# A change to a kernel

A Trainium2 kernel in raw Bass. Each change is traced through the code before it is run; then its result is given, and at the end why.

## The inputs

The reference program's inputs, by name, type and shape:

~~~text
L0_attn_x: float32 [16, 256, 128]
L0_attn_W: float32 [128, 384]
L0_ffn_router_w: float32 [8, 128]
L0_ffn_rg: float32 [8, 128, 512]
L0_ffn_ru: float32 [8, 128, 512]
L0_ffn_rd: float32 [8, 512, 128]
L0_ffn_sg: float32 [128, 1024]
L0_ffn_su: float32 [128, 1024]
L0_ffn_sd: float32 [1024, 128]
L1_attn_in_proj_weight: float32 [384, 128]
L1_attn_in_proj_bias: float32 [384]
L1_attn_out_proj_weight: float32 [128, 128]
L1_attn_out_proj_bias: float32 [128]
L1_ffn_w_red: float32 [128, 16]
L1_ffn_wg: float32 [8, 16]
L1_ffn_w1: float32 [8, 128, 512]
L1_ffn_b1: float32 [8, 512]
L1_ffn_w2: float32 [8, 512, 128]
L1_ffn_b2: float32 [8, 128]
~~~

## The kernel

This version passes the check below. Parts that the changes do not touch are left out, as marked.

~~~python
from contextlib import ExitStack
import numpy as np
import concourse.bass as bass
import concourse.mybir as mybir
F32 = mybir.dt.float32
BF16 = mybir.dt.bfloat16
I32 = mybir.dt.int32
U32 = mybir.dt.uint32
ALU = mybir.AluOpType
ACT = mybir.ActivationFunctionType
AX = mybir.AxisListType.X
P = 128
BATCH, SEQ, D = 16, 256, 128
T = BATCH * SEQ
NT = T // P
QT = SEQ // P
LN_EPS = 1e-5
NEG = -9e15
E0, I0, IS0 = 8, 512, 1024
CAP = 5 * T // 4 // E0
CT = CAP // P
SLOTS = E0 * CAP
HALF = CAP // 2
RMS_EPS = float(np.finfo(np.float32).eps)
GT = 4
NG = NT // GT
BIG = 3e38
NH, HD = 16, 8
SLOPES = [float(np.float32(2.0 ** (-0.5 * (i + 1)))) for i in range(NH)]
MAX_BIAS = 8.0
PARTS = 3
TILE = 32
HG = P // TILE
KROWS = PARTS * PARTS * HD
LIN = KROWS
MROW = LIN + 2 * PARTS
KALL = MROW + PARTS
FULL = 2
CLAMPED = 9
RING = 4
PR = 3 * HG
QK_SCALE = float(HD) ** -0.5
E1, I1, GD = 8, 512, 16
TILES = NT + E1 - 1
ROW = D + 4
XR = 8
ID_ROW = D + 1
NO_TOKEN = 1 << 20
W_ALL = 2 * I1 + I1 // P + D
EXP_LAG = 25
COMBINE_0, COMBINE_1, STATS, VARIANCE, NORM, TURN, HT, QKV, QK_COPY, VALUES = -42, -41, -39, -38, -33, -30, -29, -26, -25, -19
SPLIT_MAX_0, SPLIT_MAX_1, TURN_MAX, COPY_MAX = NH + 1, NH + 2, NH + 4, NH + 5
FACTOR, WEIGH, KEEP = EXP_LAG + 2, EXP_LAG + 5, EXP_LAG + 6
BACK = NH - 1 + WEIGH + 2
TURN_0, DIVIDE_0, TURN_1, DIVIDE_1 = BACK, BACK + 1, BACK + 3, BACK + 6
TURN_OUT, COPY_OUT, OUT = BACK + 8, BACK + 9, BACK + 11
RESIDUAL, RESIDUAL_STATS, RESIDUAL_VARIANCE = BACK + 13, BACK + 15, BACK + 20
ROOT, PARTS_QK, OUTPUT_BIAS, ROOT_5 = VARIANCE + 1, QK_COPY + 1, NORM + 13, BACK + 21
NORM_5, TURN_5, COPY_5, ROUTER_5, LOGITS_5 = BACK + 24, BACK + 26, BACK + 27, BACK + 29, BACK + 30
FIRST_SLOT, LAST_SLOT = COMBINE_0, NH * (BATCH - 1) + LOGITS_5 + 1
def bf16_parts(value):
    parts, rest = [], np.float32(value)
    for _ in range(PARTS):
        bits = int(np.array(rest, np.float32).view(np.uint32))
        bits = (bits + 0x7FFF + ((bits >> 16) & 1)) & 0xFFFF0000
        part = np.array(bits, np.uint32).view(np.float32)
        parts.append(float(part))
        rest = np.float32(rest - part)
    return parts
SLOPE_PARTS = [bf16_parts(s) for s in SLOPES]
BIAS_PARTS = [len([v for v in SLOPE_PARTS[h] if v]) for h in range(FULL)]
STRIP = [sum(BIAS_PARTS[:h]) for h in range(FULL)]
FACTORS = CLAMPED - FULL
def capped_from(h, k):
    return min((P * k + int(MAX_BIAS / SLOPES[h]) + 1) // 2 * 2, SEQ)
def factors_to(n):
    c, h = divmod(n, NH)
    return FACTORS * c + min(max(h + 1 - FULL, 0), FACTORS)
def batch_at(slot, offset):
    c, r = divmod(slot - offset, NH)
    return c if r == 0 and 0 <= c < BATCH else None
def head_at(slot, offset):
    n = slot - offset
    return n if 0 <= n < NH * BATCH else None
def alive(b, n):
    return not isinstance(b, int) or 0 <= b < n
def pipelined(eng, step, n, lag, peel=2, places=2, ahead=0):
    for b in range(peel):
        step(b, b % places)
    with eng.Fori(peel // places, (n - ahead) // places) as i:
        for k in range(places):
            step(places * i + k, k)
    for b in range(n - ahead, n + lag):
        step(b, b % places)
def build(nc, t):
    ctx = ExitStack()
    with ctx:
        _build(nc, t, ctx)
def _build(nc, t, ctx):
    def sb(name, shape, dt=F32):
        return ctx.enter_context(nc.sbuf_tensor(name, shape, dt))
    def sem(name):
        return ctx.enter_context(nc.semaphore(name))
    bank = [ctx.enter_context(nc.psum_tensor(f"bank{n}", [P, 512], F32)) for n in range(8)]
# ... lines 105 to 151 left out
    ARENA = 37040
    arena = sb("arena", [P, ARENA])
    used = [0]
    def carve(shape, dt=F32):
        n = int(np.prod(shape[1:])) * (2 if dt == BF16 else 4) // 4
        a = arena[:, used[0]:used[0] + n]
        used[0] += n
        assert used[0] <= ARENA, used
        if dt != F32:
            a = a.bitcast(dt)
        if len(shape) > 2:
            names = "abcde"[:len(shape) - 1]
            a = a.rearrange(f"p ({' '.join(names)}) -> p {' '.join(names)}",
                            **{n: m for n, m in zip(names[1:], shape[2:])})
        return a
    hidden = carve([P, 2, IS0 // P, GT * P])
    after_hidden, used[0] = used[0], 0
    wqkv = carve([P, 3 * D])
    keep = carve([P, QT, SEQ])
# ... lines 171 to 183 left out
    probsT = carve([P, QT, SEQ])
    used[0] = max(used[0], after_hidden)
    xf = carve([P, NT, D])
    xfT = carve([P, T])
    h4 = carve([P, 2, GT, D])
    xf_tile = carve([P, 2, GT * P])
    w_router = carve([P, E0])
    w_sg = carve([P, IS0])
    w_su = carve([P, IS0])
    w_sd = carve([P, IS0 // P, D])
    sil = carve([P, 2, GT * P])
    w_eg = carve([P, 2, I0])
    w_eu = carve([P, 2, I0])
    w_ed = carve([P, 2, I0 // P, D])
    xg = carve([P, 2, CT, ID_ROW])
    xgT = carve([P, 2, CAP])
    eo = carve([P, 2, CT, D])
    r_rms = carve([P, NT])
    rk = [carve([P, NT, 2]) for _ in range(4)]
    send_rows = carve([P, 4, 2, ID_ROW])
    send_slot = sb("send_slot", [P, 4, 2], U32)
    after_routed = used[0]
    used[0] = 0
    qs = carve([P, RING, NH, SEQ], BF16)
    ks = carve([P, RING, NH, SEQ], BF16)
    given = carve([P, 2, 2 * QT, D])
    bn3 = carve([P, 2, QT, 6])
    mv = carve([P, 2, QT, 3])
    rstd3 = carve([P, 2, QT])
    h3 = carve([P, 2, QT, D])
    hT3 = carve([P, SEQ])
    qkf = carve([P, 2, SEQ])
    part = carve([P, 2, PARTS, SEQ], BF16)
    v3 = carve([P, RING, QT, NH, TILE])
    biased = [rt[k].rearrange("p t e -> p (t e)") for k in range(4)]
    nmax3 = carve([P, 2, QT, NH])
    max_rest = carve([P, QT, NH])
    max_part = carve([P, QT, PARTS, NH], BF16)
    max_rows = carve([P, 2, SEQ], BF16)
    oTu = carve([P, NH // HG, SEQ])
    rinv3 = carve([P, QT, NH])
    o3 = carve([P, QT, D])
    oT3 = carve([P, SEQ])
    prT3 = carve([P, PR, QT, SEQ])
    bn5 = carve([P, 2, QT, 6])
    mv5 = carve([P, 2, QT, 2])
    h5 = carve([P, 2, QT, D])
    h5T = carve([P, SEQ])
    used[0] = max(used[0], after_routed)
    strip_a = carve([P, sum(BIAS_PARTS[:FULL]), SEQ + P], BF16)
    factor = carve([P, FACTORS, SEQ])
    rel = carve([P, SEQ + P])
    bias_f = carve([P, SEQ + P])
    bias_r = carve([P, SEQ + P])
    q_row = carve([P, SEQ], BF16)
    k_row = carve([P, SEQ], BF16)
    one_row = carve([P, SEQ], BF16)
    slope_rows = carve([P, SEQ], BF16)
    used[0] = 0
    w_all = carve([P, E1, W_ALL])
    w_own = carve([P, 4, W_ALL])
    xr = carve([P, XR, ROW])
    hj = carve([P, 2, D])
    hjT = carve([P, 2, P])
    gj = carve([P, 2, I1 // P, P])
    yj = carve([P, 2, D])
    rj = carve([P, 2, D])
    XC = 4
    x_in = [sem(f"x_in{c}") for c in range(XC)]
    w_in = sem("w_in")
    const_zero = sem("const_zero")
    const_done = sem("const_done")
    stats_done = sem("stats_done")
    var_done = sem("var_done")
    rstd_done = sem("rstd_done")
    dve_chain = sem("dve_chain")
    ln_done = sem("ln_done")
    wqk_mm = sem("wqk_mm")
    wqk_done = sem("wqk_done")
    tr_done = sem("tr_done")
    hT_done = sem("hT_done")
    qk_mm = sem("qk_mm")
    v_mm = sem("v_mm")
    qk_done = sem("qk_done")
    v_done = sem("v_done")
    s_mm = sem("s_mm")
    s_read = sem("s_read")
    mask_a = sem("mask_a")
    mask_done = sem("mask_done")
    exp_done = sem("exp_done")
# ... lines 274 to 318 left out
    tr3 = sem("tr3")
    hT3_done = sem("hT3_done")
    qk3_mm = sem("qk3_mm")
    v3_mm = sem("v3_mm")
    qk3_done = sem("qk3_done")
    v3_done = sem("v3_done")
    split = sem("split")
    parts_done = sem("parts_done")
    parts_out = [sem(f"parts_out{k}") for k in range(2)]
    qk3_in = [sem(f"qk3_in{k}") for k in range(RING)]
    strip_step = sem("strip_step")
    slope_set = sem("slope_set")
    slope_in = sem("slope_in")
    rows_set = sem("rows_set")
    factor_set = sem("factor_set")
    factored = sem("factored")
    rows_in = sem("rows_in")
    max_split = sem("max_split")
# ... lines 337 to 342 left out
    max3_done = sem("max3_done")
    exp3_done = sem("exp3_done")
    pv3_mm = sem("pv3_mm")
    po_copied = sem("po_copied")
    ob_tr = sem("ob_tr")
    rinv3_done = sem("rinv3_done")
# ... lines 349 to 386 left out
    xg_dram = nc.dram_tensor("xg_rows", (SLOTS + 2 * T, ID_ROW), F32).ap()
    back_dram = nc.dram_tensor("back_rows", (2 * T, D), F32).ap()
    sorted_dram = nc.dram_tensor("sorted_rows", (TILES * P, ROW), F32).ap()
    out_rows = t["out"].rearrange("b s d -> (b s) d")
    part_dram = nc.dram_tensor("qk_parts", (2, 2, PARTS, P, SEQ), BF16).ap()
    def wait_apart(eng, *waits):
        for s, v in waits:
            eng.wait_ge(s, v)
            eng.sem_inc(waits_met, 1)
    block = ctx.enter_context(nc.Block())
    def psum_T(p):
        return bank[0][:, 256 * p:256 * p + 256]
    def psum_V(p):
        return bank[2][:, 256 * p:256 * p + 256]
    @block.sync
    def _(sp):
# ... lines 403 to 424 left out
        def load_weights(e, p):
            if alive(e - 2, E0):
                sp.wait_ge(down_mm, NG + e - 1)
            sp.dma_start(w_eg[:, p], t["L0_ffn_rg"][bass.ds(e, 1)].rearrange("a d f -> d (a f)")).then_inc(ew_in[p], 16)
            sp.dma_start(w_eu[:, p], t["L0_ffn_ru"][bass.ds(e, 1)].rearrange("a d f -> d (a f)")).then_inc(ew_in[p], 16)
            sp.dma_start(w_ed[:, p], t["L0_ffn_rd"][bass.ds(e, 1)].rearrange("a (c f) d -> f (a c) d", f=P)).then_inc(ew_in[p], 16)
        def load_expert(e, p):
            if alive(e, E0):
                if alive(e - 2, E0):
                    sp.wait_ge(xg_tr, e - 1)
                    sp.wait_ge(back_rows_done, e - 1)
                sp.dma_start(xg[:, p], xg_dram[bass.ds(CAP * e, CAP)].rearrange("(j p) d -> p j d", p=P)).then_inc(xg_in[p], 16)
                if not isinstance(e, int) or e >= 2:
                    load_weights(e, p)
# ... lines 439 to 443 left out
        def replicate(c):
            wait_apart(sp, (parts_done, c + 1), *([(qk3_in[(c - 2) % RING], 192 * ((c - 2) // RING + 1))] if c >= 2 else []))
            sp.dma_start(part_dram[c % 2].rearrange("w a p t -> p (w a) t"), part.rearrange("p w a t -> p (w a) t")).then_inc(parts_out[c % 2], 16)
            wait_apart(sp, (parts_out[c % 2], 16 * (c // 2 + 1)), *([(st3_mm, NH * (c - RING + 1))] if c >= RING else []))
            rows = part_dram[c % 2].rearrange("w a (d h) t -> w (a d) h t", d=HD)
            for a in range(PARTS):
                r = PARTS * HD * a
                sp.dma_start(ks[r:r + PARTS * HD, c % RING], rows[1]).then_inc(qk3_in[c % RING], 16)
                for k in range(PARTS):
                    sp.dma_start(qs[r + HD * k:r + HD * k + HD, c % RING], rows[0, HD * a:HD * a + HD]).then_inc(qk3_in[c % RING], 16)
        def load_given(c):
            if c >= 2:
                wait_apart(sp, (comb_done, c - 1))
            sp.dma_start(given[:, c % 2].rearrange("p (u k) d -> p u (k d)", u=QT),
                         back_dram[2 * SEQ * c:2 * SEQ * (c + 1)].rearrange("(u p k) d -> p u (k d)", u=QT, p=P)).then_inc(given_in[c % 2], 16)
        def send_max(c):
            wait_apart(sp, (max_rows_done, c + 1))
            sp.dma_start(qs[MROW:KALL, c % RING], max_rows[0:PARTS * NH, c % 2]).then_inc(max_in[c % 2], 16)
        for k in range(2):
            sp.wait_ge(eo_out[k], 16 * CT * E0 // 2)
        load_given(0)
        load_given(1)
        sp.wait_ge(rows_set, 1)
        for r in range(RING):
            for dst, first, src in ((qs, LIN, q_row), (qs, LIN + PARTS, slope_rows), (ks, LIN, slope_rows),
                                    (ks, LIN + PARTS, k_row), (ks, MROW, one_row)):
# ... lines 470 to 472 left out
        load_given(3)
        sp.wait_ge(rows_in, 16 * 5 * RING)
        replicate(1)
        for c in range(BATCH):
# ... lines 477 to 486 left out
        def sorted_rows(j, p):
            if alive(j - XR, TILES):
                sp.wait_ge(rj_done, j - XR + 1)
            sp.dma_start(xr[:, p], sorted_dram[bass.ds(P * j, P)]).then_inc(xr_in[p], 16)
# ... lines 491 to 495 left out
    def _(pool):
# ... lines 497 to 504 left out
        def rsqrt(n):
            pool.wait_ge(var_done, n + 1)
            nc.gpsimd.tensor_tensor(rstd[:], var[:], minus_half[:], ALU.pow).then_inc(rstd_done, 1)
# ... lines 508 to 541 left out
        def keep_rows(g, p):
            wait_apart(pool, (h4_done, g + 1))
            nc.gpsimd.tensor_copy(xf[:, bass.ds(GT * g, GT), :], h4[:, p]).then_inc(xf_done, 1)
# ... lines 545 to 565 left out
        def strip(ins):
            strip_steps[0] += 1
            ins.then_inc(strip_step, 1)
            wait_apart(pool, (strip_step, strip_steps[0]))
        def bias_strips():
            pool.wait_ge(slope_in, 16)
            strip(nc.gpsimd.iota(rel, pattern=[[1, SEQ + P]], base=-P, channel_multiplier=-1, allow_small_or_imprecise_dtypes=True))
            for h in range(FULL):
                parts, n = [strip_a[:, STRIP[h] + a, :] for a in range(BIAS_PARTS[h])], BIAS_PARTS[h]
                strip(nc.gpsimd.tensor_scalar(bias_f, rel, SLOPES[h], MAX_BIAS, ALU.mult, ALU.min))
                strip(nc.gpsimd.tensor_copy(parts[0], bias_f))
                if n == PARTS:
                    strip(nc.gpsimd.tensor_tensor(bias_r, bias_f, parts[0], ALU.subtract))
                    strip(nc.gpsimd.tensor_copy(parts[1], bias_r))
                    strip(nc.gpsimd.tensor_tensor(parts[2], bias_r, parts[1], ALU.subtract))
            for h in range(FULL, CLAMPED):
                f = factor[:, h - FULL, :]
                strip(nc.gpsimd.tensor_scalar(f, rel[:, P:P + SEQ], -SLOPES[h], MAX_BIAS, ALU.mult, ALU.add))
                strip(nc.gpsimd.tensor_scalar(f, f, 0.0, None, ALU.min))
            n = PARTS * NH
            strip(nc.gpsimd.memset(one_row[0:n], 1.0))
            strip(nc.gpsimd.iota(rel[0:n, 0:SEQ], pattern=[[1, SEQ]], base=0, channel_multiplier=0, allow_small_or_imprecise_dtypes=True))
            strip(nc.gpsimd.tensor_copy(q_row[0:n], rel[0:n, 0:SEQ]))
            strip(nc.gpsimd.tensor_scalar(k_row[0:n], rel[0:n, 0:SEQ], -1.0, None, ALU.mult))
            nc.gpsimd.tensor_scalar(slope_rows[0:n], one_row[0:n], slope_col[:, 0:1], None, ALU.mult).then_inc(rows_set, 1)
        bias_strips()
        def places(e):
            pool.wait_ge(xg_in[e % 2], 16 * (e // 2 + 1))
            nc.gpsimd.tensor_copy(back_row[:, e, :, 0], xg[:, e % 2, :, D]).then_inc(back_rows_done, 1)
        def give_back(e):
            p = e % 2
            wait_apart(pool, (back_rows_done, e + 1), (down_read, NG + e + 1))
            for j in range(CT):
                nc.gpsimd.indirect_dma_start(out=back_dram, out_offset=bass.IndirectOffsetOnAxis(ap=back_row[:, e, j, :], axis=0),
                                             in_=eo[:, p, j, :], in_offset=None, bounds_check=2 * T - 1,
                                             oob_is_err=False).then_inc(eo_out[p], 16)
# ... lines 602 to 607 left out
        def root(c):
            pool.wait_ge(var3_done, c + 1)
            nc.gpsimd.tensor_tensor(rstd3[:, c % 2], mv[:, c % 2, :, 2], minus_half[:, 0:QT], ALU.pow).then_inc(rstd3_done, 1)
        def parts(c):
            wait_apart(pool, (qk3_done, c + 1), *([(parts_out[(c - 1) % 2], 16 * ((c - 1) // 2 + 1))] if c >= 1 else []))
            nc.gpsimd.tensor_copy(part[:, :, 0, :], qkf).then_inc(split, 1)
            wait_apart(pool, (split, 3 * c + 1))
            nc.gpsimd.tensor_tensor(qkf, qkf, part[:, :, 0, :], ALU.subtract).then_inc(split, 1)
            wait_apart(pool, (split, 3 * c + 2))
            nc.gpsimd.tensor_copy(part[:, :, 1, :], qkf).then_inc(split, 1)
            wait_apart(pool, (split, 3 * c + 3))
            nc.gpsimd.tensor_tensor(part[:, :, 2, :], qkf, part[:, :, 1, :], ALU.subtract).then_inc(parts_done, 1)
        def output_bias(c):
            pool.wait_ge(h3_done, c + 1)
            xs = x[:, QT * c:QT * c + QT, :]
            nc.gpsimd.tensor_tensor(xs, xs, bo[:].unsqueeze(1).to_broadcast([P, QT, D]), ALU.add).then_inc(bo_done, 1)
        def root5(e):
            shift, scale = xw[:, QT * e:QT * e + QT, D + 2], xw[:, QT * e:QT * e + QT, D + 3]
            pool.wait_ge(var5_done, e + 1)
            nc.gpsimd.tensor_scalar(scale, mv5[:, e % 2, :, 1], LN_EPS, None, ALU.add).then_inc(root5_step, 1)
            nc.gpsimd.tensor_scalar(shift, mv5[:, e % 2, :, 0], -1.0, None, ALU.mult).then_inc(root5_step, 1)
            pool.wait_ge(root5_step, 3 * e + 2)
            nc.gpsimd.tensor_tensor(scale, scale, minus_half[:, 0:QT], ALU.pow).then_inc(root5_step, 1)
            pool.wait_ge(root5_step, 3 * e + 3)
            nc.gpsimd.tensor_tensor(shift, shift, scale, ALU.mult).then_inc(rstd5_done, 1)
        def apply_factor(n):
            c, h = divmod(n, NH)
            pool.wait_ge(exp3_done, n + 1)
            if n == FULL:
                pool.wait_ge(factor_set, 1)
            for k in range(QT):
                first = capped_from(h, k)
                if first < SEQ:
                    pr = prT3[:, n % PR, k, first:SEQ]
                    last = nc.gpsimd.tensor_tensor(pr, pr, factor[:, h - FULL, first - P * k:SEQ - P * k], ALU.mult)
            last.then_inc(factored, 1)
        for slot3 in range(FIRST_SLOT, LAST_SLOT):
            n = head_at(slot3, FACTOR)
            if n is not None and FULL <= n % NH < CLAMPED:
                apply_factor(n)
            if (c := batch_at(slot3, ROOT)) is not None:
                root(c)
            if (c := batch_at(slot3, PARTS_QK)) is not None:
                parts(c)
            if (c := batch_at(slot3, OUTPUT_BIAS)) is not None:
                output_bias(c)
            if (c := batch_at(slot3, ROOT_5)) is not None:
                root5(c)
        def send_sorted(i):
            nc.gpsimd.indirect_dma_start(out=sorted_dram, out_offset=bass.IndirectOffsetOnAxis(ap=slot5[:, i, :], axis=0),
                                         in_=xw[:, i, :], in_offset=None).then_inc(sent5, 16)
        def store(j, p):
            wait_apart(pool, (rj_done, j + 1))
            nc.gpsimd.indirect_dma_start(out=out_rows, out_offset=bass.IndirectOffsetOnAxis(ap=token[:, p, :], axis=0),
                                         in_=rj[:, p, :], in_offset=None, bounds_check=T - 1,
                                         oob_is_err=False).then_inc(stored[p], 16)
# ... lines 664 to 668 left out
    def hidden_e(p):
        return hidden[:, p].rearrange("p c t -> p (c t)")[:, 0:I0 // P * CAP].rearrange("p (c t) -> p c t", t=CAP)
    def eo_count(e, p):
        return 8 * CT * (e - p)
    @block.vector
    def _(dve):
        def link(ins):
            chain[0] += 1
            ins.then_inc(dve_chain, 1)
            dve.wait_ge(dve_chain, chain[0])
# ... lines 679 to 767 left out
        def first_max(values, n, onehot, index, best):
            eq, cand = rt[4], rt[5]
            link(nc.vector.tensor_reduce(best, values, AX, ALU.max))
            link(nc.vector.tensor_tensor(eq, values, best.unsqueeze(2).to_broadcast([P, NT, E0]), ALU.is_equal))
            link(nc.vector.scalar_tensor_tensor(out=cand, in0=eq, scalar=-float(E0), in1=iota_e[:], op0=ALU.mult, op1=ALU.add))
            link(nc.vector.tensor_reduce(index, cand, AX, ALU.min))
            link(nc.vector.tensor_scalar(index, index, float(E0), None, ALU.add))
            link(nc.vector.tensor_tensor(onehot, iota_e[:], index.unsqueeze(2).to_broadcast([P, NT, E0]), ALU.is_equal))
        def ranks(out, counted):
            totals, upto = rt[4], rt[5]
            dve.wait_ge(counted, 1)
            link(nc.vector.tensor_copy(totals, bank[7][:, 256:512].rearrange("p (t e) -> p t e", e=E0)))
            for e in range(E0):
                last = nc.vector.tensor_tensor_scan(upto[:, :, e], ones_t[:], totals[:, :, e], 0.0, ALU.mult, ALU.add)
            link(last)
            link(nc.vector.tensor_tensor(out, upto, totals, ALU.subtract))
            link(nc.vector.tensor_tensor(out, out, bank[7][:, 0:256].rearrange("p (t e) -> p t e", e=E0), ALU.add))
# ... lines 785 to 826 left out
        def product(n, k, out, free):
            dve.wait_ge(sil_done, n + 1)
            if free is not None:
                dve.wait_ge(down_mm, free)
            nc.vector.tensor_tensor(out, sil[:, k, 0:out.shape[1]], bank[4 + k][:, 0:out.shape[1]], ALU.mult).then_inc(hid_done, 1)
        def shared(g, p):
            for c in range(8):
                if alive(g, NG):
                    product(8 * g + c, c % 2, hidden[:, p, c, :], g - 1 if alive(g - 2, NG) else None)
                d, q = g - 1, 1 - p
                if c == 4 and alive(d, NG):
                    dve.wait_ge(down_mm, d + 1)
                    xs = x[:, bass.ds(GT * d, GT), :]
                    nc.vector.tensor_tensor(xs, bank[6 + q][:].rearrange("p (j d) -> p j d", d=D), xs, ALU.add).then_inc(down_read, 1)
        pipelined(dve, shared, NG, 1, 4)
        def routed(s, p):
            e, q = s - 1, 1 - p
            for k in range(8):
# ... lines 845 to 847 left out
                d = s - 2
                if k == 4 and alive(d, E0):
                    dve.wait_ge(down_mm, NG + d + 1)
                    if alive(d - 2, E0):
# ... lines 852 to 856 left out
        link(nc.vector.tensor_scalar(bqk[:, 0:1], bqk[:, 0:1], QK_SCALE, None, ALU.mult))
        link(nc.vector.memset(v3.rearrange("p b u h d -> p (b u h d)"), 1.0))
        def combine(c, k):
            p = c % 2
# ... lines 861 to 864 left out
            for u in range(QT):
                last = nc.vector.scalar_tensor_tensor(out=x[:, 2 * c + u, :], in0=given[:, p, 2 * u + k, :],
                                                      scalar=gate_w[:, 2 * c + u, k:k + 1], in1=x[:, 2 * c + u, :],
                                                      op0=ALU.mult, op1=ALU.add)
                if k == 0:
                    last.then_inc(comb_a, 1)
            if k == 1:
                last.then_inc(comb_done, 1)
        def norm3_stats(c):
            wait_apart(dve, (comb_done, c + 1), *([(rstd3_done, c - 1)] if c >= 2 else []))
            for u in range(QT):
                last = nc.vector.bn_stats(bn3[:, c % 2, u, :], x[:, 2 * c + u, :])
            last.then_inc(bn3_step, 1)
        def norm3_variance(c):
            p = c % 2
            wait_apart(dve, (bn3_step, 2 * c + 1))
            for u in range(QT):
                last = nc.vector.bn_aggr(mv[:, p, u, 0:2], bn3[:, p, u, :])
            last.then_inc(bn3_step, 1)
            dve.wait_ge(bn3_step, 2 * c + 2)
            nc.vector.tensor_scalar(mv[:, p, :, 2], mv[:, p, :, 1], LN_EPS, None, ALU.add).then_inc(var3_done, 1)
        def norm3(c):
            dve.wait_ge(rstd3_done, c + 1)
            if c >= 2:
                dve.wait_ge(tr3, c - 1)
            for u in range(QT):
                last = nc.vector.tensor_scalar(h3[:, c % 2, u, :], x[:, 2 * c + u, :], mv[:, c % 2, u, 0:1], rstd3[:, c % 2, u:u + 1],
                                               ALU.subtract, ALU.mult)
            last.then_inc(h3_done, 1)
        def values(c):
            dve.wait_ge(v3_mm, c + 1)
            if c >= RING:
                dve.wait_ge(pv3_mm, NH // HG * (c - RING + 1))
            for u in range(QT):
                last = nc.vector.tensor_tensor(v3[:, c % RING, u, :, 0:HD], bank[6][:, SEQ + D * u:SEQ + D * u + D].rearrange("p (h d) -> p h d", d=HD),
                                               bv[:].rearrange("p (h d) -> p h d", d=HD), ALU.add)
            last.then_inc(v3_done, 1)
        def row_max(n):
            c, h = divmod(n, NH)
            wait_apart(dve, (s3_mm, n + 1), *([(max3_done, n - 1)] if n >= 2 else []))
            if h == 0 and c >= 2:
                dve.wait_ge(max_parts_done, c - 1)
            for u in range(QT):
                last = nc.vector.tensor_tensor_reduce(biased[n % 2 * QT + u], bank[n % 2][:, SEQ * u:SEQ * u + SEQ],
                                                      alibi[:, h, P * (1 - u):P * (1 - u) + SEQ], -1.0, BIG,
                                                      ALU.add, ALU.min, nmax3[:, c % 2, u, h:h + 1])
            last.then_inc(max3_done, 1)
        def max_parts_0(c):
            wait_apart(dve, (max3_done, NH * (c + 1)), *([(max_tr, c)] if c >= 1 else []))
            nm = nmax3[:, c % 2]
            nc.vector.tensor_copy(max_part[:, :, 0, :], nm).then_inc(max_split, 1)
            dve.wait_ge(max_split, 3 * c + 1)
            nc.vector.tensor_tensor(max_rest, nm, max_part[:, :, 0, :], ALU.subtract).then_inc(max_split, 1)
        def max_parts_1(c):
            dve.wait_ge(max_split, 3 * c + 2)
            nc.vector.tensor_copy(max_part[:, :, 1, :], max_rest).then_inc(max_split, 1)
            dve.wait_ge(max_split, 3 * c + 3)
            nc.vector.tensor_tensor(max_part[:, :, 2, :], max_rest, max_part[:, :, 1, :], ALU.subtract).then_inc(max_parts_done, 1)
        def divide(e, u):
            sums = bank[5][:].rearrange("p (n d) -> p n d", d=TILE)
            dve.wait_ge(ob_tr, QT * e + u + 1)
            nc.vector.reciprocal(rinv3[:, u], sums[:, :, HD]).then_inc(rinv3_done, 1)
            if u == 0 and e >= 1:
                dve.wait_ge(oT3_tr, e)
            dve.wait_ge(rinv3_done, QT * e + u + 1)
            nc.vector.tensor_tensor(o3[:, u].rearrange("p (h d) -> p h d", d=HD), sums[:, :, 0:HD],
                                    rinv3[:, u].unsqueeze(2).to_broadcast([P, NH, HD]), ALU.mult).then_inc(o3_done, 1)
        def residual(e):
            dve.wait_ge(bo_done, e + 1)
            dve.wait_ge(out3_mm, e + 1)
            xs = x[:, QT * e:QT * e + QT, :]
            nc.vector.tensor_tensor(xs, bank[5][:, 0:SEQ].rearrange("p (u d) -> p u d", d=D), xs, ALU.add).then_inc(res3_done, 1)
        def residual_stats(e):
            wait_apart(dve, (res3_done, e + 1))
            for u in range(QT):
                last = nc.vector.bn_stats(bn5[:, e % 2, u, :], x[:, QT * e + u, :])
            last.then_inc(st5_done, 1)
        def residual_variance(e):
            wait_apart(dve, (st5_done, e + 1), *([(rstd5_done, e - 1)] if e >= 2 else []))
            for u in range(QT):
                last = nc.vector.bn_aggr(mv5[:, e % 2, u, :], bn5[:, e % 2, u, :])
            last.then_inc(var5_done, 1)
        for slot3 in range(FIRST_SLOT, LAST_SLOT):
            n = head_at(slot3, 1)
            if n is not None:
                row_max(n)
            if (c := batch_at(slot3, SPLIT_MAX_0)) is not None:
                max_parts_0(c)
            if (c := batch_at(slot3, SPLIT_MAX_1)) is not None:
                max_parts_1(c)
            if (c := batch_at(slot3, COMBINE_0)) is not None:
                combine(c, 0)
            if (c := batch_at(slot3, COMBINE_1)) is not None:
                combine(c, 1)
            if (c := batch_at(slot3, STATS)) is not None:
                norm3_stats(c)
            if (c := batch_at(slot3, VARIANCE)) is not None:
                norm3_variance(c)
            if (c := batch_at(slot3, NORM)) is not None:
                norm3(c)
            if (c := batch_at(slot3, VALUES)) is not None:
                values(c)
            if (c := batch_at(slot3, DIVIDE_0)) is not None:
                divide(c, 0)
            if (c := batch_at(slot3, DIVIDE_1)) is not None:
                divide(c, 1)
            if (c := batch_at(slot3, RESIDUAL)) is not None:
                residual(c)
            if (c := batch_at(slot3, RESIDUAL_STATS)) is not None:
                residual_stats(c)
            if (c := batch_at(slot3, RESIDUAL_VARIANCE)) is not None:
                residual_variance(c)
        dve.wait_ge(lg5_done, BATCH)
# ... lines 978 to 1026 left out
    def _(act):
# ... lines 1028 to 1062 left out
        def keep_xT(g, p):
            act.wait_ge(xft_done, g + 1)
            nc.scalar.activation(xfT[:, bass.ds(GT * P * g, GT * P)], xf_tile[:, p], ACT.Copy).then_inc(xfT_done, 1)
# ... lines 1066 to 1068 left out
        def silu(n, k, width):
            act.wait_ge(gu_mm, n + 1)
            if not isinstance(n, int) or n >= 2:
                act.wait_ge(hid_done, n - 1)
            nc.scalar.activation(sil[:, k, 0:width], bank[2 + k][:, 0:width], ACT.Silu).then_inc(sil_done, 1)
        def shared(g, p):
            for c in range(8):
                silu(8 * g + c, c % 2, GT * P)
        pipelined(act, shared, NG, 0)
        def routed(s, p):
            if alive(s, E0):
                act.wait_ge(xg_tr, s + 1)
                if alive(s - 2, E0):
                    act.wait_ge(gu_mm, 8 * NG + 8 * (s - 1))
                nc.scalar.activation(xgT[:, p, 0:512], bank[0][:], ACT.Copy)
                nc.scalar.activation(xgT[:, p, 512:CAP], bank[1][:, 0:P], ACT.Copy).then_inc(xgT_done, 1)
            e = s - 1
            if alive(e, E0):
                for k in range(8):
                    silu(8 * NG + 8 * e + k, k % 2, HALF)
        pipelined(act, routed, E0, 1, 4)
        def exponent(n):
            act.wait_ge(st3_mm, n + 1)
            if n >= PR:
                act.wait_ge(pv3_mm, n // HG - PR // HG + 1)
            nc.scalar.activation(prT3[:, n % PR].rearrange("p k t -> p (k t)"), bank[2 + n % 2][:], ACT.Exp).then_inc(exp3_done, 1)
        def keep_group(g):
            act.wait_ge(pv3_mm, g + 1)
            c, k = divmod(g, NH // HG)
            if k == 0 and c >= 1:
                act.wait_ge(ob_tr, QT * c)
            nc.scalar.activation(oTu[:, k, :], bank[4][:, 0:SEQ], ACT.Copy).then_inc(po_copied, 1)
        def turned(c):
            act.wait_ge(tr3, c + 1)
            if c >= 1:
                act.wait_ge(v3_mm, c)
            nc.scalar.activation(hT3, bank[6][:, 0:SEQ], ACT.Copy).then_inc(hT3_done, 1)
        def copy_qk(c):
            act.wait_ge(qk3_mm, c + 1)
            if c >= 1:
                act.wait_ge(parts_done, c)
            nc.scalar.activation(qkf[:, 0], bank[7][:, 0:SEQ], ACT.Identity, scale=QK_SCALE, bias=bqk[:, 0:1])
            nc.scalar.activation(qkf[:, 1], bank[7][:, SEQ:2 * SEQ], ACT.Identity, bias=bqk[:, 1:2]).then_inc(qk3_done, 1)
        def copy_max(c):
            act.wait_ge(max_tr, c + 1)
            if c >= 2:
                act.wait_ge(max_in[c % 2], 16 * (c // 2))
            nc.scalar.activation(max_rows[0:PARTS * NH, c % 2], bank[7][0:PARTS * NH, 0:P].bitcast(BF16), ACT.Copy).then_inc(max_rows_done, 1)
        def copy_oT(e):
            act.wait_ge(oT3_tr, e + 1)
            if e >= 1:
                act.wait_ge(out3_mm, e)
            nc.scalar.activation(oT3, bank[5][:, 0:SEQ], ACT.Copy).then_inc(oT3_done, 1)
        def norm5(e):
            act.wait_ge(rstd5_done, e + 1)
            if e >= 2:
                act.wait_ge(tr5, e - 1)
            for u in range(QT):
                i = QT * e + u
                last = nc.scalar.activation(h5[:, e % 2, u, :], x[:, i, :], ACT.Identity, scale=xw[:, i, D + 3:D + 4],
                                            bias=xw[:, i, D + 2:D + 3])
            last.then_inc(h5_done, 1)
        def turned5(e):
            act.wait_ge(tr5, e + 1)
            if e >= 1:
                act.wait_ge(router5_mm, e)
            nc.scalar.activation(h5T, bank[7][:, 0:SEQ], ACT.Copy).then_inc(h5T_done, 1)
        def keep_logits(e):
            act.wait_ge(router5_mm, e + 1)
            nc.scalar.activation(lg5[:, QT * e:QT * e + QT, :].rearrange("p t e -> p (t e)"), bank[7][:, SEQ:SEQ + QT * E1], ACT.Copy).then_inc(lg5_done, 1)
        act.wait_ge(rows_set, 1)
        nc.scalar.activation(factor.rearrange("p h t -> p (h t)"), factor.rearrange("p h t -> p (h t)"), ACT.Exp).then_inc(factor_set, 1)
        for slot3 in range(FIRST_SLOT, LAST_SLOT):
            n = head_at(slot3, EXP_LAG + 1)
            if n is not None:
                exponent(n)
            n = head_at(slot3, KEEP)
            if n is not None and n % HG == HG - 1:
                keep_group(n // HG)
            if (c := batch_at(slot3, HT)) is not None:
                turned(c)
            if (c := batch_at(slot3, QK_COPY)) is not None:
                copy_qk(c)
            if (c := batch_at(slot3, COPY_MAX)) is not None:
                copy_max(c)
            if (c := batch_at(slot3, COPY_OUT)) is not None:
                copy_oT(c)
            if (c := batch_at(slot3, NORM_5)) is not None:
                norm5(c)
            if (c := batch_at(slot3, COPY_5)) is not None:
                turned5(c)
            if (c := batch_at(slot3, LOGITS_5)) is not None:
                keep_logits(c)
        act.wait_ge(less_done, 1)
# ... lines 1163 to 1180 left out
    def _(pe):
# ... lines 1182 to 1258 left out
        def count(counted):
            nc.tensor.matmul(bank[7][:, 0:256], upper[:], picked_b.rearrange("p t e -> p (t e)"), start=True, stop=True)
            nc.tensor.matmul(bank[7][:, 256:512], ones_b[:], picked_b.rearrange("p t e -> p (t e)"),
                             start=True, stop=True).then_inc(counted, 1)
        pe.wait_ge(w_shared_in, 64)
        def gate_up(n, k, width, wg, wu, rhs):
            if not isinstance(n, int) or n >= 2:
                pe.wait_ge(hid_done, n - 1)
            nc.tensor.matmul(bank[2 + k][:, 0:width], wg, rhs, start=True, stop=True)
            nc.tensor.matmul(bank[4 + k][:, 0:width], wu, rhs, start=True, stop=True).then_inc(gu_mm, 1)
        def shared(g, p):
            for c in range(8):
                if alive(g, NG):
                    if c == 0:
                        pe.wait_ge(xfT_done, g + 1)
                    gate_up(8 * g + c, c % 2, 512, w_sg[:, P * c:P * c + P], w_su[:, P * c:P * c + P],
                            xfT[:, bass.ds(512 * g, 512)])
                if isinstance(g, int) and g == 0 and c == 1:
                    pe.wait_ge(picked, 1)
                    pe.wait_ge(gate_done, 1)
                    count(count_mm)
                d, q = g - 1, 1 - p
                if c == 1 and alive(d, NG):
                    pe.wait_ge(hid_done, 8 * (d + 1))
                    if alive(d - 2, NG):
# ... lines 1284 to 1292 left out
        def routed(s, p):
# ... lines 1294 to 1297 left out
                for j in range(CT):
                    last = nc.tensor.transpose(bank[j // 4][:, P * (j % 4):P * (j % 4) + P], xg[:, p, j, 0:D], ident[:])
                last.then_inc(xg_tr, 1)
            e, q = s - 1, 1 - p
            for k in range(8):
                if alive(e, E0):
                    c, half = k // 2, k % 2
                    if k == 0:
                        pe.wait_ge(xgT_done, e + 1)
                        pe.wait_ge(ew_in[q], 24 * (e - q) + 48)
                    gate_up(8 * NG + 8 * e + k, half, HALF, w_eg[:, q, P * c:P * c + P], w_eu[:, q, P * c:P * c + P],
                            xgT[:, q, HALF * half:HALF * half + HALF])
                d = s - 2
                if k == 1 and alive(d, E0):
                    pe.wait_ge(hid_done, 8 * NG + 8 * (d + 1))
                    pe.wait_ge(down_read, NG + d)
                    for j in range(CT):
                        for f in range(I0 // P):
                            last = nc.tensor.matmul(bank[6 + j // 4][:, D * (j % 4):D * (j % 4) + D],
                                                    hidden_e(p)[:, f, P * j:P * j + P], w_ed[:, p, f, :],
                                                    start=(f == 0), stop=(f == I0 // P - 1))
                    last.then_inc(down_mm, 1)
        pipelined(pe, routed, E0, 2, 4)
        pe.wait_ge(w3_in, 128)
        def turn(c):
            pe.wait_ge(h3_done, c + 1)
            if c >= 1:
                pe.wait_ge(v3_done, c)
            for u in range(QT):
                last = nc.tensor.transpose(bank[6][:, P * u:P * u + P], h3[:, c % 2, u, :], ident[:])
            last.then_inc(tr3, 1)
        def project(c):
            pe.wait_ge(hT3_done, c + 1)
            if c >= 1:
                pe.wait_ge(qk3_done, c)
                pe.wait_ge(v3_done, c)
            if c >= 3:
                pe.wait_ge(max_rows_done, c - 2)
            for a in range(2):
                last = nc.tensor.matmul(bank[7][:, SEQ * a:SEQ * a + SEQ], w3[:, D * a:D * a + D], hT3, start=True, stop=True)
            last.then_inc(qk3_mm, 1)
            for u in range(QT):
                last = nc.tensor.matmul(bank[6][:, SEQ + D * u:SEQ + D * u + D], hT3[:, P * u:P * u + P],
                                        w3[:, 2 * D:3 * D], start=True, stop=True)
            last.then_inc(v3_mm, 1)
        def score(n):
            c, h = divmod(n, NH)
            if h == 0:
                pe.wait_ge(qk3_in[c % RING], 192 * (c // RING + 1))
            if n >= 2:
                pe.wait_ge(max3_done, n - 1)
            for u in range(QT):
                last = nc.tensor.matmul(bank[n % 2][:, SEQ * u:SEQ * u + SEQ], qs[0:KROWS, c % RING, h, P * u:P * u + P],
                                        ks[0:KROWS, c % RING, h, :], start=True, stop=True)
            last.then_inc(s3_mm, 1)
        def turn_max(c):
            pe.wait_ge(max_parts_done, c + 1)
            if c >= 1:
                pe.wait_ge(max_rows_done, c)
            pe.wait_ge(qk3_done, min(c + 3, BATCH))
            if c >= 4:
                pe.wait_ge(lg5_done, c - 3)
            for u in range(QT):
                last = nc.tensor.transpose(bank[7][0:PARTS * NH, P // 2 * u:P // 2 * u + P // 2].bitcast(BF16),
                                           max_part[:, u].rearrange("p a h -> p (a h)"), ident_b[:])
            last.then_inc(max_tr, 1)
        def score_turned(n):
            c, h = divmod(n, NH)
            if h == 0:
                pe.wait_ge(max_in[c % 2], 16 * (c // 2 + 1))
            if n == 0:
                pe.wait_ge(rows_in, 16 * 5 * RING)
            if n >= 2:
                pe.wait_ge(exp3_done, n - 1)
            for k in range(QT):
                out = bank[2 + n % 2][:, SEQ * k:SEQ * k + SEQ]
                biases = range(BIAS_PARTS[h]) if h < FULL else ()
                last = nc.tensor.matmul(out, ks[0:KALL, c % RING, h, P * k:P * k + P], qs[0:KALL, c % RING, h, :],
                                        start=True, stop=not biases)
                for a in biases:
                    last = nc.tensor.matmul(out, ident_b[:], strip_a[:, STRIP[h] + a, P * (1 - k):P * (1 - k) + SEQ],
                                            start=False, stop=(a == len(biases) - 1))
            last.then_inc(st3_mm, 1)
        def weigh(g):
            c, k = divmod(g, NH // HG)
            pe.wait_ge(exp3_done, HG * (g + 1))
            if k * HG < CLAMPED:
                pe.wait_ge(factored, factors_to(HG * g + HG - 1))
            if k == 0:
                pe.wait_ge(v3_done, c + 1)
            if g >= 1:
                pe.wait_ge(po_copied, g)
            for u in range(QT):
                for j in range(HG):
                    last = nc.tensor.matmul(bank[4][TILE * j:TILE * j + TILE, 0:SEQ], v3[:, c % RING, u, HG * k + j, :],
                                            prT3[:, (HG * g + j) % PR, u, :], start=(u == 0), stop=(u == QT - 1))
            last.then_inc(pv3_mm, 1)
        def turn_back(e, u):
            pe.wait_ge(po_copied, NH // HG * (e + 1))
            if u == 0 and e >= 1:
                pe.wait_ge(res3_done, e)
            if u > 0:
                pe.wait_ge(o3_done, QT * e + u)
            for g in range(NH // HG):
                last = nc.tensor.transpose(bank[5][:, P * g:P * g + P], oTu[:, g, P * u:P * u + P], ident[:])
            last.then_inc(ob_tr, 1)
        def turn_out(e):
            pe.wait_ge(o3_done, QT * (e + 1))
            for u in range(QT):
                last = nc.tensor.transpose(bank[5][:, P * u:P * u + P], o3[:, u, :], ident[:])
            last.then_inc(oT3_tr, 1)
        def project_out(e):
            pe.wait_ge(oT3_done, e + 1)
            for u in range(QT):
                last = nc.tensor.matmul(bank[5][:, D * u:D * u + D], oT3[:, P * u:P * u + P], w_out[:], start=True, stop=True)
            last.then_inc(out3_mm, 1)
        def turn5(e):
            pe.wait_ge(h5_done, e + 1)
            pe.wait_ge(qk3_done, min(e + 7, BATCH))
            pe.wait_ge(max_rows_done, min(e + 4, BATCH))
            if e >= 1:
                pe.wait_ge(lg5_done, e)
            for u in range(QT):
                last = nc.tensor.transpose(bank[7][:, P * u:P * u + P], h5[:, e % 2, u, :], ident[:])
            last.then_inc(tr5, 1)
        def route5(e):
            if e == 0:
                pe.wait_ge(gate_done, 2)
            pe.wait_ge(h5T_done, e + 1)
            for u in range(QT):
                last = nc.tensor.matmul(bank[7][:, SEQ + E1 * u:SEQ + E1 * u + E1], h5T[:, P * u:P * u + P], w_gate[:], start=True, stop=True)
            last.then_inc(router5_mm, 1)
        for slot3 in range(FIRST_SLOT, LAST_SLOT):
            n = head_at(slot3, 0)
            if n is not None:
                score(n)
            n = head_at(slot3, EXP_LAG)
            if n is not None:
                score_turned(n)
            n = head_at(slot3, WEIGH)
            if n is not None and n % HG == HG - 1:
                weigh(n // HG)
            if (c := batch_at(slot3, TURN)) is not None:
                turn(c)
            if (c := batch_at(slot3, QKV)) is not None:
                project(c)
            if (c := batch_at(slot3, TURN_MAX)) is not None:
                turn_max(c)
            if (c := batch_at(slot3, TURN_0)) is not None:
                turn_back(c, 0)
            if (c := batch_at(slot3, TURN_1)) is not None:
                turn_back(c, 1)
            if (c := batch_at(slot3, TURN_OUT)) is not None:
                turn_out(c)
            if (c := batch_at(slot3, OUT)) is not None:
                project_out(c)
            if (c := batch_at(slot3, TURN_5)) is not None:
                turn5(c)
            if (c := batch_at(slot3, ROUTER_5)) is not None:
                route5(c)
        pe.wait_ge(picked5, 1)
        count(count5_mm)
        def tile_step(j, p):
            if alive(j, TILES):
                pe.wait_ge(hj_done, j + 1)
                if alive(j - 2, TILES):
                    pe.wait_ge(hjT_done, j - 1)
                nc.tensor.transpose(bank[p % 2][:, 0:P], hj[:, p % 2], ident[:]).then_inc(trj, 1)
            c, q, q2 = j - 1, (p - 1) % 4, (p - 1) % 2
            if alive(c, TILES):
                pe.wait_ge(hjT_done, c + 1)
                pe.wait_ge(own_done, c + 1)
                if alive(c - 2, TILES):
                    pe.wait_ge(gelu_done, c - 1)
                for f in range(I1 // P):
                    last = nc.tensor.matmul(bank[2 + q2][:, P * f:P * f + P], w_own[:, q, P * f:P * f + P], hjT[:, q2],
                                            start=True, stop=True)
# ... lines 1475 to 1485 left out
_INS = ["L0_attn_x", "L0_attn_W", "L0_ffn_router_w", "L0_ffn_rg", "L0_ffn_ru", "L0_ffn_rd", "L0_ffn_sg", "L0_ffn_su",
        "L0_ffn_sd", "L1_attn_in_proj_weight", "L1_attn_in_proj_bias", "L1_attn_out_proj_weight",
        "L1_attn_out_proj_bias", "L1_ffn_w_red", "L1_ffn_wg", "L1_ffn_w1", "L1_ffn_b1", "L1_ffn_w2", "L1_ffn_b2"]
def layout(inputs):
# ... lines 1490 to 1499 left out
    w, b = a.pop("L1_attn_in_proj_weight"), a.pop("L1_attn_in_proj_bias")
    by_d = [i.reshape(NH, HD, *i.shape[1:]).swapaxes(0, 1).reshape(i.shape) for i in (w[:D], w[D:2 * D], b[:D], b[D:2 * D])]
    a["w3"] = np.concatenate([by_d[0], by_d[1], w[2 * D:]]).T
    a["bqk"] = np.stack(by_d[2:], axis=1)
# ... lines 1504 to 1507 left out
OUT_SHAPE = (BATCH, SEQ, D)
def kernel(**inputs):
    import concourse.bacc as _bacc
    from concourse.bass_utils import run_bass_kernel_spmd as _run
    arrays = layout(inputs)
    nc = _bacc.Bacc("TRN2", target_bir_lowering=False, num_devices=1)
    t = {n: nc.dram_tensor(f"in_{n}", a.shape, mybir.dt.from_np(a.dtype), kind="ExternalInput").ap()
         for n, a in arrays.items()}
    t["out"] = nc.dram_tensor("out_x", OUT_SHAPE, F32, kind="ExternalOutput").ap()
    build(nc, t)
    r = _run(nc, [{f"in_{n}": a for n, a in arrays.items()}], core_ids=[0])
    return r.results[0]["out_x"]
~~~

## The check

Each version is built for the chip and then run in the instruction-level simulator with its race detector on. The run must end, and the outputs must be finite and agree with the reference within bounds. A version can fail by a data race, a semaphore race, a deadlock, NaN or inf, wrong values, a read of memory that it has not written, or a refusal by the build. The simulator fills memory that was never written with NaN and refuses most reads of bytes that still belong to an earlier tile.

## Change 1, to the kernel above

~~~diff
--- before.py
+++ after.py
@@ -48,15 +48,15 @@
 NO_TOKEN = 1 << 20
 W_ALL = 2 * I1 + I1 // P + D
 EXP_LAG = 25
-COMBINE_0, COMBINE_1, STATS, VARIANCE, NORM, TURN, HT, QKV, QK_COPY, VALUES = -42, -41, -39, -38, -33, -30, -29, -26, -25, -19
+COMBINE_0, COMBINE_1, STATS, VARIANCE, ROOT, NORM, OUTPUT_BIAS = -42, -41, -38, -37, -36, -35, -29
+TURN, HT, VALUE, QK, QK_COPY, PARTS_QK, VALUES = -32, -31, -27, -26, -25, -24, -24
 SPLIT_MAX_0, SPLIT_MAX_1, TURN_MAX, COPY_MAX = NH + 1, NH + 2, NH + 4, NH + 5
-FACTOR, WEIGH, KEEP = EXP_LAG + 2, EXP_LAG + 5, EXP_LAG + 6
-BACK = NH - 1 + WEIGH + 2
-TURN_0, DIVIDE_0, TURN_1, DIVIDE_1 = BACK, BACK + 1, BACK + 3, BACK + 6
-TURN_OUT, COPY_OUT, OUT = BACK + 8, BACK + 9, BACK + 11
-RESIDUAL, RESIDUAL_STATS, RESIDUAL_VARIANCE = BACK + 13, BACK + 15, BACK + 20
-ROOT, PARTS_QK, OUTPUT_BIAS, ROOT_5 = VARIANCE + 1, QK_COPY + 1, NORM + 13, BACK + 21
-NORM_5, TURN_5, COPY_5, ROUTER_5, LOGITS_5 = BACK + 24, BACK + 26, BACK + 27, BACK + 29, BACK + 30
+FACTOR, WEIGH_0, WEIGH_1, KEEP = EXP_LAG + 2, EXP_LAG + 6, EXP_LAG + 7, EXP_LAG + 8
+BACK = NH - 1 + KEEP + 1
+TURN_0, DIVIDE_0, TURN_1, DIVIDE_1 = BACK, BACK + 2, BACK + 3, BACK + 4
+TURN_OUT, COPY_OUT, OUT = BACK + 7, BACK + 9, BACK + 12
+RESIDUAL, RESIDUAL_STATS, RESIDUAL_VARIANCE, ROOT_5 = BACK + 13, BACK + 14, BACK + 15, BACK + 19
+NORM_5, TURN_5, COPY_5, ROUTER_5, LOGITS_5 = BACK + 22, BACK + 27, BACK + 28, BACK + 31, BACK + 32
 FIRST_SLOT, LAST_SLOT = COMBINE_0, NH * (BATCH - 1) + LOGITS_5 + 1
 def bf16_parts(value):
     parts, rest = [], np.float32(value)
@@ -1101,7 +1101,7 @@
         def turned(c):
             act.wait_ge(tr3, c + 1)
             if c >= 1:
-                act.wait_ge(v3_mm, c)
+                act.wait_ge(qk3_mm, c)
             nc.scalar.activation(hT3, bank[6][:, 0:SEQ], ACT.Copy).then_inc(hT3_done, 1)
         def copy_qk(c):
             act.wait_ge(qk3_mm, c + 1)
@@ -1326,16 +1326,18 @@
             for u in range(QT):
                 last = nc.tensor.transpose(bank[6][:, P * u:P * u + P], h3[:, c % 2, u, :], ident[:])
             last.then_inc(tr3, 1)
-        def project(c):
-            pe.wait_ge(hT3_done, c + 1)
+        def project_qk(c):
             if c >= 1:
                 pe.wait_ge(qk3_done, c)
-                pe.wait_ge(v3_done, c)
             if c >= 3:
                 pe.wait_ge(max_rows_done, c - 2)
             for a in range(2):
                 last = nc.tensor.matmul(bank[7][:, SEQ * a:SEQ * a + SEQ], w3[:, D * a:D * a + D], hT3, start=True, stop=True)
             last.then_inc(qk3_mm, 1)
+        def project_v(c):
+            pe.wait_ge(hT3_done, c + 1)
+            if c >= 1:
+                pe.wait_ge(v3_done, c)
             for u in range(QT):
                 last = nc.tensor.matmul(bank[6][:, SEQ + D * u:SEQ + D * u + D], hT3[:, P * u:P * u + P],
                                         w3[:, 2 * D:3 * D], start=True, stop=True)
@@ -1378,20 +1380,21 @@
                     last = nc.tensor.matmul(out, ident_b[:], strip_a[:, STRIP[h] + a, P * (1 - k):P * (1 - k) + SEQ],
                                             start=False, stop=(a == len(biases) - 1))
             last.then_inc(st3_mm, 1)
-        def weigh(g):
+        def weigh(g, u):
             c, k = divmod(g, NH // HG)
-            pe.wait_ge(exp3_done, HG * (g + 1))
-            if k * HG < CLAMPED:
-                pe.wait_ge(factored, factors_to(HG * g + HG - 1))
-            if k == 0:
-                pe.wait_ge(v3_done, c + 1)
-            if g >= 1:
-                pe.wait_ge(po_copied, g)
-            for u in range(QT):
-                for j in range(HG):
-                    last = nc.tensor.matmul(bank[4][TILE * j:TILE * j + TILE, 0:SEQ], v3[:, c % RING, u, HG * k + j, :],
-                                            prT3[:, (HG * g + j) % PR, u, :], start=(u == 0), stop=(u == QT - 1))
-            last.then_inc(pv3_mm, 1)
+            if u == 0:
+                pe.wait_ge(exp3_done, HG * (g + 1))
+                if k * HG < CLAMPED:
+                    pe.wait_ge(factored, factors_to(HG * g + HG - 1))
+                if k == 0:
+                    pe.wait_ge(v3_done, c + 1)
+                if g >= 1:
+                    pe.wait_ge(po_copied, g)
+            for j in range(HG):
+                last = nc.tensor.matmul(bank[4][TILE * j:TILE * j + TILE, 0:SEQ], v3[:, c % RING, u, HG * k + j, :],
+                                        prT3[:, (HG * g + j) % PR, u, :], start=(u == 0), stop=(u == QT - 1))
+            if u == QT - 1:
+                last.then_inc(pv3_mm, 1)
         def turn_back(e, u):
             pe.wait_ge(po_copied, NH // HG * (e + 1))
             if u == 0 and e >= 1:
@@ -1434,13 +1437,18 @@
             n = head_at(slot3, EXP_LAG)
             if n is not None:
                 score_turned(n)
-            n = head_at(slot3, WEIGH)
+            n = head_at(slot3, WEIGH_0)
             if n is not None and n % HG == HG - 1:
-                weigh(n // HG)
+                weigh(n // HG, 0)
+            n = head_at(slot3, WEIGH_1)
+            if n is not None and n % HG == HG - 1:
+                weigh(n // HG, 1)
             if (c := batch_at(slot3, TURN)) is not None:
                 turn(c)
-            if (c := batch_at(slot3, QKV)) is not None:
-                project(c)
+            if (c := batch_at(slot3, VALUE)) is not None:
+                project_v(c)
+            if (c := batch_at(slot3, QK)) is not None:
+                project_qk(c)
             if (c := batch_at(slot3, TURN_MAX)) is not None:
                 turn_max(c)
             if (c := batch_at(slot3, TURN_0)) is not None:
~~~

### Trace

1. The hunks, in order.
 - Constants: slot offsets change. ROOT, PARTS_QK and OUTPUT_BIAS are now literals. QKV splits into VALUE=-27 and QK=-26, VALUES moves from -19 to -24, WEIGH splits into WEIGH_0=31 and WEIGH_1=32, KEEP=33, and the BACK family moves.
 - `turned`: the wait before `hT3` is rewritten changes from `v3_mm` to `qk3_mm`.
 - `project` becomes `project_qk` (bank 7, `qk3_mm`) and `project_v` (bank 6, `v3_mm`). The `hT3_done` wait stays only in `project_v`.
 - `weigh(g, u)`: half of the group per call, in bank 4, with `pv3_mm` incremented at u=1.
 - PE slot loop: dispatches the four new steps.

2. Numbers. HG = 128/32 = 4, NH//HG = 4 groups per batch, PR = 12, QT = 2, RING = 4. KEEP = 33, so BACK = 15 + 33 + 1 = 49 (it was 15 + 30 + 2 = 47). TURN_5 = 76, COPY_5 = 77, ROUTER_5 = 80, LOGITS_5 = 81. FIRST_SLOT stays -42.

3. Does `project_qk` read `hT3` before it is written? It has no `hT3_done` wait. For batch c, `project_v(c)` is in PE slot 16c-27 and `project_qk(c)` in 16c-26, on the same in-order queue. `project_v` executes `pe.wait_ge(hT3_done, c + 1)` first, so the wait precedes the bank 7 matmuls too. Closed by that line.

4. Is `hT3` overwritten under a reader? `turned(c)` now waits `qk3_mm >= c`. The qk matmuls of batch c-1 are issued after its v matmuls, and the Trainium skill's TensorE page says MATMULs complete in program order. The later increment therefore covers both readers.

5. Bank 6. `turn(c)` writes columns 0:256 after `v3_done >= c`, so the DVE read by `values(c-1)` is over. ACT's copy of batch c-1 was met by PE through `hT3_done` in `project_v(c-1)`. `project_v(c)` waits for ACT's copy of batch c. `values(c)` waits for `v3_mm >= c+1`, and the next bank 6 write, `turn(c+1)`, waits for `v3_done >= c+1`. No overlap remains.

6. Bank 7 with the moved TURN_5. `project_qk(c)` is at 16c-26, `turn_max(c)` at 16c+20, `turn5(e)` at 16e+76, `route5(e)` at 16e+80.
 - Before `turn5(e)`: 16c-26 < 16e+76 gives c <= e+6, and the wait is `qk3_done` e+7. It matches.
 - `turn_max(e+3)` is at 16e+68, covered by `max_rows_done` e+4. `turn_max(e+4)` is at 16e+84, after `route5(e)`, and waits `lg5_done` e+1.
 - `project_qk(e+7)` is at 16e+86, after that same PE wait, and it waits for `max_rows_done` e+5.
 Every bank 7 hand-over is still held by a wait.

7. Normalisation chain. COMBINE_1 -41, STATS -38, VARIANCE -37, ROOT -36, NORM -35, TURN -32, HT -31 each follow their producer. OUTPUT_BIAS at -29 waits `h3_done >= c+1`, so the read of `x` by `norm3` is over before Pool adds `bo`. Lines of `combine` are left out; its slots did not move.

8. `weigh` halves. Group g has its last head n = 4g+3, so u=0 is issued in slot 4g+34 and u=1 in 4g+35; the next group starts at 4g+38. Each j has its own quadrant of bank 4, `start=(u == 0)` opens it, and nothing else writes bank 4 between. `keep_group` waits `pv3_mm >= g+1`, which fires only at u=1. The sums are unharmed by the split.

9. Does `exponent` still find its ring place? n=12 is in ACT slot 38 and waits `pv3_mm >= 1`, set by group 0 in slot 35. n=16 is in slot 42 and waits for 2, set in slot 39. The producer stays earlier.

10. `values` moved earlier while `weigh` moved later. Can DVE's wait still be met? The lines:
 `if c >= RING: dve.wait_ge(pv3_mm, NH // HG * (c - RING + 1))`
 First trip with c >= 4 is c=4: slot 64-24 = 40, and the wait is `pv3_mm >= 4`. The fourth increment comes from group 3, u=1, last head n=15, PE slot 15+32 = 47. DVE in slot 40 waits for PE slot 47.

11. Can PE reach slot 47 while DVE stands in slot 40? `score(n)` runs at the top of slot n and holds `pe.wait_ge(max3_done, n - 1)`. `row_max(n)` runs in DVE slot n+1. In slot 40 DVE executes `row_max(39)` first, so `max3_done` reaches 40, then it stops in `values(4)`.
 - PE slot 41: `score(41)` needs 40. It is met.
 - PE slot 42: `score(42)` needs 41, which only `row_max(40)` gives, in DVE slot 41, behind `values(4)` on DVE's queue.
 PE stops in slot 42. Groups completed by then are g=0 (slot 35) and g=1 (slot 39); g=2 would finish in slot 43 and g=3 in 47. `pv3_mm` stands at 2, and DVE needs 4.

12. Is there another incrementer of `pv3_mm` or `max3_done`? The printed lines give only `weigh` and `row_max`. Nor does either engine pass a blocked wait: DVE is FIFO, and PE's `score(42)` wait precedes the `weigh` calls in the queue. The Trainium skill's TensorE page allows only LDWEIGHTS to be pulled ahead, not a MATMUL, so weigh's increment cannot overtake.

13. Check against the old constants, since the same pair existed. Old `values(4)` was in slot 64-19 = 45, and old `weigh(3)` in 15+30 = 45. In slot 45 PE needs `max3_done >= 44`, given by `row_max(43)` in DVE slot 44, already past. The old pair met exactly in one slot; the new gap is seven slots, and PE can run only about one slot ahead of DVE.

14. Weighing. Steps 3 to 9 leave the data hazards closed as far as the printed lines show. Steps 10 to 12 give a cycle that holds on every schedule: DVE in `values(4)` waits for `weigh(3, 1)`, and PE in `score(42)` waits for `row_max(40)` behind `values(4)`. Batches 0 to 3 skip the wait, so the run should proceed to slot 40 and then stop with both engines waiting. The forecast is a deadlock.

Verdict before the run: it deadlocks (chance of passing: 2 in 100).

### Result

The version deadlocked.

~~~text
DeadlockException: Deadlock detected!
simulate(): machine quiescent with 31 timeline(s) still parked — deadlock:
  core 0 I-1355: parked on SemWait { wait: SyncWait { sync_type: semaphore, id: 172, ant_name: Some("var3_done"), wait_mode: sem_ge_imm, wait_value: Some(6), wait_reg: None }, receive_overhead_ns: 35 }
  core 0 I-293: parked on SemWait { wait: SyncWait { sync_type: semaphore, id: 199, ant_name: Some("max_rows_done"), wait_mode: sem_ge_imm, wait_value: Some(3), wait_reg: None }, receive_overhead_ns: 0 }
  core 0 I-3758: parked on SemWait { wait: SyncWait { sync_type: semaphore, id: 206, ant_name: Some("pv3_mm"), wait_mode: sem_ge_imm, wait_value: Some(4), wait_reg: None }, receive_overhead_ns: 7 }
[cut]
~~~

## Trying a fix

Step 10 found it. The message's `pv3_mm` wait for 4 is DVE in `values(4)`, needing `weigh(3, 1)`; `var3_done` 6 is Pool's `root(5)`, `max_rows_done` 3 is `send_max(2)`, both downstream. The rest is cut. VALUES must be late enough for that increment: -17.

~~~diff
--- before.py
+++ after.py
@@ -50,5 +50,5 @@
 EXP_LAG = 25
 COMBINE_0, COMBINE_1, STATS, VARIANCE, ROOT, NORM, OUTPUT_BIAS = -42, -41, -38, -37, -36, -35, -29
-TURN, HT, VALUE, QK, QK_COPY, PARTS_QK, VALUES = -32, -31, -27, -26, -25, -24, -24
+TURN, HT, VALUE, QK, QK_COPY, PARTS_QK, VALUES = -32, -31, -27, -26, -25, -24, -17
 SPLIT_MAX_0, SPLIT_MAX_1, TURN_MAX, COPY_MAX = NH + 1, NH + 2, NH + 4, NH + 5
 FACTOR, WEIGH_0, WEIGH_1, KEEP = EXP_LAG + 2, EXP_LAG + 6, EXP_LAG + 7, EXP_LAG + 8
~~~

`values(c)` now stands in slot 16c-17, where PE issues the last `weigh` of batch c-4. There `score` needs only `row_max` from the slot before, so PE arrives. `turn(c+1)`, in slot 16c-16, waits for `v3_done` from one slot earlier, and `weigh` needs these values only in slot 16c+34. No space or count changes. The moved output stages also have earlier producers; the risk is a hazard hidden later, or one in left-out lines. Chance of passing: 85 in 100.

The patched version passed the check.

The pass confirms that the `pv3_mm` cycle is gone and that no second fault shows in the simulator; the patched version was not run on a chip. The patch cures the fault. It gives up the earlier VALUES of the change, landing even later than the old -19, and keeps the split projection and `weigh`. By the same count -18 would also do: `values(4)` then follows `row_max(45)` in slot 46. No run tested that.

## Why change 1 failed

The deciding rule comes from the code: an in-order queue must not wait for an increment whose producer can only run after that queue's own later work. Before the change both steps fell in slot 45, where PE needed `max3_done` 44, given in Vector slot 44, so `weigh(3)` could still be reached while Vector waited. The same semaphore cycle would hang a chip (not run).

The trace in hindsight. Steps 10 and 11 decided it, step 12 closed other incrementers and reordering, and step 13 explained why the old offsets ran. The printed part of the message does not name `score(42)`, so that partner of the cycle rests on the code. The patched version keeps the split projection, the split `weigh` and every moved offset but VALUES, and passes, which agrees with steps 3 to 9 in the simulator, though it settles nothing about the chip. Step 7 did not examine `combine` further, since some of its lines (861 to 864) are left out and its slots did not move.

To carry over. When slot offsets of a software-pipelined schedule move, recompute for every wait between engines, ring-reuse waits included, the consumer's slot and the producer's slot at the first trip with the wait, and compare the gap with how far the per-slot waits, here `max3_done`, let one engine run ahead.
